# First raw-semaphore version of the fused group-norm, LIF recurrence and residual product: five engine programs over 128 steps, with an eight-slot x ring and a three-product float32r split

A Trainium2 kernel in raw Bass, reviewed for correctness before it was run.

## The reference

~~~python
import numpy as np
import jax
import jax.numpy as jnp
def _softmax(x, axis=-1):
    return jax.nn.softmax(x, axis=axis)
def _gelu(x):
    return jax.nn.gelu(x, approximate=True)
def _silu(x):
    return jax.nn.silu(x)
def _sigmoid(x):
    return jax.nn.sigmoid(x)
def _layernorm(x, axis=-1, eps=1e-5):
    m = jnp.mean(x, axis=axis, keepdims=True)
    v = jnp.var(x, axis=axis, keepdims=True)
    return (x - m) / jnp.sqrt(v + eps)
def _scatter_add(tgt, idx, src, axis=0):
    return tgt.at[idx].add(src)
def _segment_sum(src, seg, n):
    return jax.ops.segment_sum(src, seg, n)
kernel_name = 'mk_conv_preact_d1_conv_nchw8_9882b9'
def setup_inputs(seed: int = 0):
    np.random.seed(seed)
    _w = jnp.asarray
    def _rec_inputs():
        import jax
        import jax.numpy as jnp
        _gk = jax.random.key(seed)
        x = -0.000125 + 0.9999 * jax.random.normal(jax.random.fold_in(_gk, 1), (32, 8, 256, 512), jnp.float32)
        return x
    x = _rec_inputs()
    def _L0_conv_setup():
        import jax, jax.numpy as jnp
        import numpy as np
        T, B, N, D = (32, 8, 256, 512)
        TAU = 2.0
        VTH = 1.0
        ALPHA = 4.0
        def _spike(v):
            s = jax.nn.sigmoid(ALPHA * v)
            return s + jax.lax.stop_gradient((v > 0).astype(v.dtype) - s)
        key = jax.random.key(seed)
        k0, k1, k2 = jax.random.split(key, 3)
        scale = 1.0 / np.sqrt(D)
        return {'x': jax.random.normal(k0, (T, B, N, D), jnp.float32), 'tr_mx': jnp.zeros((B, N, D), jnp.float32), 'W_lif': jax.random.normal(k1, (D, D), jnp.float32) * scale, 'b_lif': jnp.zeros((D,), jnp.float32), 'W_rec': jax.random.normal(k2, (D, D), jnp.float32) * scale, 'b_rec': jnp.zeros((D,), jnp.float32)}
    _L0_conv_all = _L0_conv_setup()
    _L0_conv_in = {k: v for k, v in _L0_conv_all.items() if k in ('tr_mx', 'W_lif', 'b_lif', 'W_rec', 'b_rec', )}
    del _L0_conv_all
    return {
        "x": x,
        "L0_conv_tr_mx": _L0_conv_in["tr_mx"],
        "L0_conv_W_lif": _L0_conv_in["W_lif"],
        "L0_conv_b_lif": _L0_conv_in["b_lif"],
        "L0_conv_W_rec": _L0_conv_in["W_rec"],
        "L0_conv_b_rec": _L0_conv_in["b_rec"],
    }
def reference(x, L0_conv_tr_mx, L0_conv_W_lif, L0_conv_b_lif, L0_conv_W_rec, L0_conv_b_rec):
    import jax
    import jax.numpy as jnp
    def _L0_conv_ref(x, tr_mx, W_lif, b_lif, W_rec, b_rec):
        import jax, jax.numpy as jnp
        import numpy as np
        T, B, N, D = (32, 8, 256, 512)
        TAU = 2.0
        VTH = 1.0
        ALPHA = 4.0
        def _spike(v):
            s = jax.nn.sigmoid(ALPHA * v)
            return s + jax.lax.stop_gradient((v > 0).astype(v.dtype) - s)
        inp = jnp.einsum('tbnd,de->tbne', x, W_lif) + b_lif
        def step(mem, i_t):
            mem = mem + (i_t - mem) / TAU
            sp = _spike(mem - VTH)
            mem = mem * (1.0 - sp)
            return (mem, sp)
        _, sp_seq = jax.lax.scan(step, tr_mx, inp)
        g = x * (1.0 - sp_seq)
        rec_x = jnp.einsum('tbnd,dp->tbnp', g, W_rec) + b_rec
        return rec_x
    def _gn(v, G=4, eps=1e-5):
        B_, C_, H_, W_ = v.shape
        g = v.reshape(B_, G, C_ // G, H_, W_)
        m = jnp.mean(g, axis=(2, 3, 4), keepdims=True)
        s = jnp.var(g, axis=(2, 3, 4), keepdims=True)
        return ((g - m) / jnp.sqrt(s + eps)).reshape(v.shape)
    def _ln_c(v, eps=1e-6):
        m = jnp.mean(v, axis=1, keepdims=True)
        s = jnp.var(v, axis=1, keepdims=True)
        return (v - m) / jnp.sqrt(s + eps)
    def _ln_t(v, eps=1e-5):
        m = jnp.mean(v, axis=-1, keepdims=True)
        s = jnp.var(v, axis=-1, keepdims=True)
        return (v - m) / jnp.sqrt(s + eps)
    def _to_tokens(v):
        B_, C_, H_, W_ = v.shape
        return v.reshape(B_, C_, H_ * W_).transpose(0, 2, 1)
    def _from_tokens(t, like):
        B_, C_, H_, W_ = like.shape
        return t.transpose(0, 2, 1).reshape(B_, C_, H_, W_)
    x = x + _L0_conv_ref(_gn(x), L0_conv_tr_mx, L0_conv_W_lif, L0_conv_b_lif, L0_conv_W_rec, L0_conv_b_rec)
    return x
_drawn_inputs = setup_inputs
def setup_inputs(seed=0):
    import zlib
    import numpy as np
    out = dict(_drawn_inputs(seed))
    spreads = {'L0_conv_tr_mx': (0.0, 0.587), 'L0_conv_b_lif': (0.0, 0.1), 'L0_conv_b_rec': (0.0, 0.1)}
    factors = {}
    for name, (base, spread) in spreads.items():
        noise = np.random.default_rng([zlib.crc32(name.encode()), seed]).standard_normal(out[name].shape)
        drawn = base * np.exp(spread * noise) if base else spread * noise
        out[name] = jnp.asarray(drawn.astype(out[name].dtype))
    for name, factor in factors.items():
        out[name] = (out[name] * factor).astype(out[name].dtype)
    return out
~~~

## The kernel

A first version; none has passed the check yet.

The kernel treats each (time, group) pair as one step of 512 rows. It group-normalises the step, transposes it, multiplies by `W_lif`, advances the membrane state, gates the normalised input, multiplies by `W_rec`, and adds the result to x. Steps are software-pipelined over the five engines with hand-placed semaphores, and a rolled loop of eight steps keeps every ring index static. Both products use float32r high and low parts with three matmuls per chunk, so spike decisions stay near fp32 accuracy. The startup stages weights and initial membrane state through ring slots that x does not need yet.

~~~python
from contextlib import ExitStack
import concourse.bass as bass
from concourse import mybir
P = 128
BANK = 512
def lif_block(nc: bass.Bass, x, tr_mx, w_lif, b_lif, w_rec, b_rec, out):
    f32 = mybir.dt.float32
    f32r = mybir.dt.float32r
    ALU = mybir.AluOpType
    ACT = mybir.ActivationFunctionType
    T, B, N, D = x.shape
    GROUPS = 4
    R = B // GROUPS * N
    TPP = R // P
    C = D // P
    S = T * GROUPS
    EPS = 1e-5
    SLOTS = 8
    AHEAD = 4
    assert R == BANK and D == BANK and TPP == C == GROUPS == 4 and 2 * GROUPS == SLOTS
    x_steps = x.rearrange("t b n d -> (t b n d)").rearrange("(s p j d) -> s p j d", p=P, j=TPP, d=D)
    out_steps = out.rearrange("t b n d -> (t b n d)").rearrange("(s p j d) -> s p j d", p=P, j=TPP, d=D)
    mem_groups = tr_mx.rearrange("b n d -> (b n d)").rearrange("(g p j d) -> g p j d", p=P, j=TPP, d=D)
    w_lif_chunks = w_lif.rearrange("(k p) e -> p k e", p=P)
    w_rec_chunks = w_rec.rearrange("(k p) e -> p k e", p=P)
    with ExitStack() as ctx:
        def sb(name, shape, dt=f32):
            return ctx.enter_context(nc.sbuf_tensor(name, shape, dt))
        def pb(name):
            return ctx.enter_context(nc.psum_tensor(name, [P, BANK], f32))
        def sem(name):
            return ctx.enter_context(nc.semaphore(name))
        x_ring = [sb(f"x_ring{i}", [P, TPP, D]) for i in range(SLOTS)]
        xn = sb("xn", [P, TPP, D])
        xT = [sb(f"xT{i}", [P, 2, C, R], f32r) for i in range(2)]
        gated = [sb(f"gated{i}", [P, 2, C, R], f32r) for i in range(2)]
        state = [sb(f"state{g}", [P, C, R]) for g in range(GROUPS)]
        u_buf = [sb(f"u{i}", [P, R]) for i in range(2)]
        wl = sb("wl", [P, 2, C, D], f32r)
        wr = sb("wr", [P, 2, C, D], f32r)
        b_rec_bc = sb("b_rec_bc", [P, D])
        b_lif_col = sb("b_lif_col", [P, C])
        ident = sb("ident", [P, P])
        averaging = sb("averaging", [P, P])
        minus_half = sb("minus_half", [P, 1])
        sums = sb("sums", [P, 2])
        squares = sb("squares", [P, 2])
        neg_mean = sb("neg_mean", [P, 2])
        var_eps = sb("var_eps", [P, 2])
        rstd = sb("rstd", [P, 2])
        shift = sb("shift", [P, 2])
        tp_ps = [pb(f"tp_ps{i}") for i in range(2)]
        y_ps = [pb(f"y_ps{i}") for i in range(2)]
        r_ps = [pb(f"r_ps{i}") for i in range(2)]
        stat_ps = pb("stat_ps")
        mem_ps = pb("mem_ps")
        x_loaded = [sem(f"x_loaded{i}") for i in range(SLOTS)]
        out_stored = [sem(f"out_stored{i}") for i in range(SLOTS)]
        w_lif_loaded = sem("w_lif_loaded")
        w_rec_loaded = sem("w_rec_loaded")
        biases_loaded = sem("biases_loaded")
        mem_loaded = [sem(f"mem_loaded{g}") for g in range(GROUPS)]
        zeros_ready = sem("zeros_ready")
        ident_ready = sem("ident_ready")
        averaging_ready = sem("averaging_ready")
        half_ready = sem("half_ready")
        wl_hi_ready = sem("wl_hi_ready")
        wl_ready = sem("wl_ready")
        wr_hi_ready = sem("wr_hi_ready")
        wr_ready = sem("wr_ready")
        mem_transposed = sem("mem_transposed")
        sum_ready = sem("sum_ready")
        mean_ready = sem("mean_ready")
        neg_mean_ready = sem("neg_mean_ready")
        squares_ready = sem("squares_ready")
        var_ready = sem("var_ready")
        var_eps_ready = sem("var_eps_ready")
        rstd_ready = sem("rstd_ready")
        shift_ready = sem("shift_ready")
        xn_ready = sem("xn_ready")
        residual_ready = sem("residual_ready")
        chunk_transposed = sem("chunk_transposed")
        hi_ready = sem("hi_ready")
        lo_ready = sem("lo_ready")
        y_ready = sem("y_ready")
        u_ready = sem("u_ready")
        gated_ready = sem("gated_ready")
        reset_done = sem("reset_done")
        state_ready = sem("state_ready")
        r_ready = sem("r_ready")
        out_ready = sem("out_ready")
        block = ctx.enter_context(nc.Block())
        LOOP_FIRST = 2
        LOOP_END = (S - LOOP_FIRST) // SLOTS * SLOTS
        LAST_Q = S - LOOP_END
        def has(b, q, d):
            return not isinstance(b, int) or 0 <= b + q + d < S
        def dma_count(b, q):
            return b * (16 // SLOTS) + 16 * (q // SLOTS + 1)
        @block.sync
        def _(sp):
            def load(b, q):
                sp.dma_start(x_ring[q % SLOTS][:], x_steps[b + q]).then_inc(x_loaded[q % SLOTS], 16)
            def store(b, q):
                sp.wait_ge(out_ready, (b + q) * TPP + TPP)
                sp.dma_start(out_steps[b + q], x_ring[q % SLOTS][:]).then_inc(out_stored[q % SLOTS], 16)
            load(0, 0)
            sp.dma_start(x_ring[7][:], w_lif_chunks).then_inc(w_lif_loaded, 16)
            sp.dma_start(b_lif_col[:], b_lif.rearrange("(c p) -> p c", p=P), allow_slow_non_contiguous=True).then_inc(biases_loaded, 16)
            sp.dma_start(b_rec_bc[:], b_rec.partition_broadcast(P)).then_inc(biases_loaded, 16)
            sp.dma_start(x_ring[4][:], mem_groups[0]).then_inc(mem_loaded[0], 16)
            load(0, 1)
            sp.dma_start(x_ring[6][:], w_rec_chunks).then_inc(w_rec_loaded, 16)
            sp.dma_start(x_ring[5][:], mem_groups[1]).then_inc(mem_loaded[1], 16)
            load(0, 2)
            sp.wait_ge(wl_ready, 1)
            sp.dma_start(x_ring[7][:], mem_groups[2]).then_inc(mem_loaded[2], 16)
            sp.wait_ge(wr_ready, 1)
            sp.dma_start(x_ring[6][:], mem_groups[3]).then_inc(mem_loaded[3], 16)
            load(0, 3)
            sp.wait_ge(mem_transposed, C)
            load(0, 4)
            sp.wait_ge(mem_transposed, 2 * C)
            load(0, 5)
            store(0, 0)
            sp.wait_ge(mem_transposed, GROUPS * C)
            def step(b, q):
                if has(b, q, AHEAD):
                    sp.wait_ge(out_stored[(q + AHEAD) % SLOTS], dma_count(b, q + AHEAD - SLOTS))
                    load(b, q + AHEAD)
                store(b, q - 1)
            with sp.Fori(0, LOOP_END // SLOTS) as i:
                b = i * SLOTS
                for q in range(LOOP_FIRST, LOOP_FIRST + SLOTS):
                    step(b, q)
            for q in range(LOOP_FIRST, LAST_Q + 1):
                step(LOOP_END, q)
            for i in range(SLOTS):
                sp.wait_ge(out_stored[i], 16 * (S // SLOTS))
        @block.gpsimd
        def _(pool):
            nc.gpsimd.memset(ident[:], 0.0).then_inc(zeros_ready, 1)
            nc.gpsimd.memset(averaging[:], 1.0 / (R * D)).then_inc(averaging_ready, 1)
            nc.gpsimd.memset(minus_half[:], -0.5).then_inc(half_ready, 1)
            pool.wait_ge(zeros_ready, 1)
            nc.gpsimd.affine_select(out=ident[:], in_=ident[:], compare_op=ALU.not_equal, fill=1.0, base=0,
                                    pattern=[[-1, P]], channel_multiplier=1).then_inc(ident_ready, 1)
            pool.wait_ge(half_ready, 1)
            pool.wait_ge(biases_loaded, 32)
            def step(b, q):
                if has(b, q, 1):
                    slot = x_ring[(q + 1) % SLOTS]
                    pool.wait_ge(xn_ready, b + q + 2)
                    nc.gpsimd.tensor_tensor(slot[:], slot[:], b_rec_bc[:].unsqueeze(1).broadcast_to([P, TPP, D]),
                                            ALU.add).then_inc(residual_ready, 1)
                if has(b, q, 2):
                    par = q % 2
                    pool.wait_ge(var_eps_ready, b + q + 3)
                    nc.gpsimd.tensor_tensor(rstd[:, par:par + 1], var_eps[:, par:par + 1], minus_half[:],
                                            ALU.pow).then_inc(rstd_ready, 1)
            for q in range(-2, LOOP_FIRST):
                step(0, q)
            with pool.Fori(0, LOOP_END // SLOTS) as i:
                b = i * SLOTS
                for q in range(LOOP_FIRST, LOOP_FIRST + SLOTS):
                    step(b, q)
            for q in range(LOOP_FIRST, LAST_Q + 1):
                step(LOOP_END, q)
        @block.scalar
        def _(act):
            def hi_part(b, q, c):
                act.wait_ge(chunk_transposed, (b + q) * C + c + 1)
                nc.scalar.activation(xT[q % 2][:, 0, c, :], tp_ps[c % 2][:], ACT.Copy).then_inc(hi_ready, 1)
            def total(b, q):
                act.wait_ge(x_loaded[q % SLOTS], dma_count(b, q))
                nc.scalar.activation(xn[:], x_ring[q % SLOTS][:], ACT.Copy,
                                     accum_out=sums[:, q % 2:q % 2 + 1]).then_inc(sum_ready, 1)
            def deviations(b, q):
                par = slice(q % 2, q % 2 + 1)
                act.wait_ge(mean_ready, b + q + 1)
                nc.scalar.activation(neg_mean[:, par], stat_ps[:, 0:1], ACT.Copy, scale=-1.0).then_inc(neg_mean_ready, 1)
                act.wait_ge(neg_mean_ready, b + q + 1)
                nc.scalar.activation(xn[:], x_ring[q % SLOTS][:], ACT.Square, bias=neg_mean[:, par],
                                     accum_out=squares[:, par]).then_inc(squares_ready, 1)
            def normalise(b, q):
                par = slice(q % 2, q % 2 + 1)
                act.wait_ge(rstd_ready, b + q + 1)
                nc.scalar.activation(shift[:, par], neg_mean[:, par], ACT.Copy,
                                     scale=rstd[:, par]).then_inc(shift_ready, 1)
                act.wait_ge(shift_ready, b + q + 1)
                nc.scalar.activation(xn[:], x_ring[q % SLOTS][:], ACT.Identity, bias=shift[:, par],
                                     scale=rstd[:, par]).then_inc(xn_ready, 1)
            def halve(b, q, e):
                act.wait_ge(reset_done, (b + q) * C + e + 1)
                st = state[q % GROUPS][:, e, :]
                nc.scalar.activation(st, st, ACT.Identity, bias=b_lif_col[:, e:e + 1], scale=0.5).then_inc(state_ready, 1)
            def first_state(g):
                for e in range(C):
                    act.wait_ge(mem_transposed, g * C + e + 1)
                    nc.scalar.activation(state[g][:, e, :], mem_ps[:], ACT.Identity,
                                         bias=b_lif_col[:, e:e + 1]).then_inc(state_ready, 1)
            def step(b, q):
                if has(b, q, 1):
                    if has(b, q, -1):
                        act.wait_ge(gated_ready, (b + q) * C)
                    for c in range(C):
                        hi_part(b, q + 1, c)
                if has(b, q, 2):
                    if has(b, q, 1):
                        act.wait_ge(chunk_transposed, (b + q + 2) * C)
                    total(b, q + 2)
                if has(b, q, -1):
                    halve(b, q - 1, 0)
                    halve(b, q - 1, 1)
                if has(b, q, 2):
                    deviations(b, q + 2)
                if has(b, q, -1):
                    halve(b, q - 1, 2)
                    halve(b, q - 1, 3)
                if has(b, q, 2):
                    normalise(b, q + 2)
            step(0, -2)
            act.wait_ge(biases_loaded, 32)
            first_state(0)
            step(0, -1)
            first_state(1)
            step(0, 0)
            first_state(2)
            first_state(3)
            step(0, 1)
            with act.Fori(0, LOOP_END // SLOTS) as i:
                b = i * SLOTS
                for q in range(LOOP_FIRST, LOOP_FIRST + SLOTS):
                    step(b, q)
            for q in range(LOOP_FIRST, LAST_Q + 1):
                step(LOOP_END, q)
        @block.vector
        def _(dve):
            def split_weight(raw, parts, loaded, hi_sem, both_sem):
                dve.wait_ge(loaded, 16)
                nc.vector.tensor_copy(parts[:, 0], raw[:]).then_inc(hi_sem, 1)
                dve.wait_ge(hi_sem, 1)
                nc.vector.tensor_tensor(parts[:, 1], raw[:], parts[:, 0].bitcast(f32), ALU.subtract).then_inc(both_sem, 1)
            def lo_part(b, q, c):
                dve.wait_ge(hi_ready, (b + q) * C + c + 1)
                nc.vector.tensor_tensor(xT[q % 2][:, 1, c, :], tp_ps[c % 2][:], xT[q % 2][:, 0, c, :].bitcast(f32),
                                        ALU.subtract).then_inc(lo_ready, 1)
            def spike(b, q, e):
                n = (b + q) * C + e + 1
                u, st = u_buf[e % 2], state[q % GROUPS][:, e, :]
                dve.wait_ge(y_ready, n)
                dve.wait_ge(state_ready, n)
                nc.vector.tensor_tensor(u[:], y_ps[e % 2][:], st, ALU.add).then_inc(u_ready, 1)
                dve.wait_ge(u_ready, n)
                nc.vector.scalar_tensor_tensor(gated[q % 2][:, :, e, :], u[:].unsqueeze(1).broadcast_to([P, 2, R]), 2.0,
                                               xT[q % 2][:, :, e, :].bitcast(f32), ALU.is_le, ALU.mult).then_inc(gated_ready, 1)
                nc.vector.scalar_tensor_tensor(st, u[:], 2.0, u[:], ALU.is_le, ALU.mult).then_inc(reset_done, 1)
            def output(b, q, j):
                dve.wait_ge(r_ready, (b + q) * TPP + j + 1)
                if j == 0:
                    dve.wait_ge(residual_ready, b + q + 1)
                rows = x_ring[q % SLOTS][:, j, :]
                nc.vector.tensor_tensor(rows, r_ps[j % 2][:], rows, ALU.add).then_inc(out_ready, 1)
            def add_eps(b, q):
                dve.wait_ge(var_ready, b + q + 1)
                nc.vector.tensor_scalar(var_eps[:, q % 2:q % 2 + 1], stat_ps[:, 1:2], EPS, None,
                                        ALU.add).then_inc(var_eps_ready, 1)
            def step(b, q):
                for part in range(4):
                    if has(b, q, 1) and part < 2:
                        lo_part(b, q + 1, 2 * part)
                        lo_part(b, q + 1, 2 * part + 1)
                    if has(b, q, 0):
                        spike(b, q, part)
                    if has(b, q, 2) and part == 2:
                        add_eps(b, q + 2)
                    if has(b, q, -1):
                        output(b, q - 1, part)
            split_weight(x_ring[7], wl, w_lif_loaded, wl_hi_ready, wl_ready)
            step(0, -2)
            split_weight(x_ring[6], wr, w_rec_loaded, wr_hi_ready, wr_ready)
            for q in range(-1, LOOP_FIRST):
                step(0, q)
            with dve.Fori(0, LOOP_END // SLOTS) as i:
                b = i * SLOTS
                for q in range(LOOP_FIRST, LOOP_FIRST + SLOTS):
                    step(b, q)
            for q in range(LOOP_FIRST, LAST_Q + 1):
                step(LOOP_END, q)
        @block.tensor
        def _(pe):
            def transpose_chunk(b, q, c):
                n = (b + q) * C + c
                if c == 0:
                    pe.wait_ge(xn_ready, b + q + 1)
                if has(b, q, -1) or c >= 2:
                    pe.wait_ge(lo_ready, n - 1)
                for j in range(TPP):
                    last = nc.tensor.transpose(tp_ps[c % 2][:, j * P:(j + 1) * P], xn[:, j, c * P:(c + 1) * P], ident[:])
                last.then_inc(chunk_transposed, 1)
            def average(column, stat, done):
                nc.tensor.matmul(stat_ps[:, column:column + 1], averaging[:], stat, start=True, stop=True).then_inc(done, 1)
            def mean(b, q):
                pe.wait_ge(sum_ready, b + q + 1)
                if has(b, q, -1):
                    pe.wait_ge(var_eps_ready, b + q)
                average(0, sums[:, q % 2:q % 2 + 1], mean_ready)
            def variance(b, q):
                pe.wait_ge(squares_ready, b + q + 1)
                average(1, squares[:, q % 2:q % 2 + 1], var_ready)
            def lif_product(b, q, e):
                if e == 0:
                    pe.wait_ge(lo_ready, (b + q) * C + C)
                if has(b, q, -1) or e >= 2:
                    pe.wait_ge(u_ready, (b + q) * C + e - 1)
                hi, lo = xT[q % 2][:, 0], xT[q % 2][:, 1]
                cols = slice(e * P, (e + 1) * P)
                for k in range(C):
                    nc.tensor.matmul(y_ps[e % 2][:], wl[:, 1, k, cols], hi[:, k, :], start=k == 0, stop=False)
                    nc.tensor.matmul(y_ps[e % 2][:], wl[:, 0, k, cols], lo[:, k, :], start=False, stop=False)
                    last = nc.tensor.matmul(y_ps[e % 2][:], wl[:, 0, k, cols], hi[:, k, :], start=False, stop=k == C - 1)
                last.then_inc(y_ready, 1)
            def rec_product(b, q, j):
                if j == 0:
                    pe.wait_ge(gated_ready, (b + q) * C + C)
                if has(b, q, -1) or j >= 2:
                    pe.wait_ge(out_ready, (b + q) * TPP + j - 1)
                hi, lo = gated[q % 2][:, 0], gated[q % 2][:, 1]
                cols = slice(j * P, (j + 1) * P)
                for k in range(C):
                    nc.tensor.matmul(r_ps[j % 2][:], lo[:, k, cols], wr[:, 0, k, :], start=k == 0, stop=False)
                    nc.tensor.matmul(r_ps[j % 2][:], hi[:, k, cols], wr[:, 1, k, :], start=False, stop=False)
                    last = nc.tensor.matmul(r_ps[j % 2][:], hi[:, k, cols], wr[:, 0, k, :], start=False, stop=k == C - 1)
                last.then_inc(r_ready, 1)
            def transpose_mem(g):
                pe.wait_ge(mem_loaded[g], 16)
                for e in range(C):
                    if g or e:
                        pe.wait_ge(state_ready, g * C + e)
                    for j in range(TPP):
                        last = nc.tensor.transpose(mem_ps[:, j * P:(j + 1) * P],
                                                   x_ring[(4, 5, 7, 6)[g]][:, j, e * P:(e + 1) * P], ident[:])
                    last.then_inc(mem_transposed, 1)
            def step(b, q):
                for part in range(4):
                    if has(b, q, 1) and part < 2:
                        transpose_chunk(b, q + 1, 2 * part)
                        transpose_chunk(b, q + 1, 2 * part + 1)
                    if has(b, q, 0):
                        lif_product(b, q, part)
                    if has(b, q, 2) and part == 1:
                        mean(b, q + 2)
                    if has(b, q, 2) and part == 2:
                        variance(b, q + 2)
                    if has(b, q, -1):
                        rec_product(b, q - 1, part)
            pe.wait_ge(ident_ready, 1)
            pe.wait_ge(averaging_ready, 1)
            step(0, -2)
            transpose_mem(0)
            step(0, -1)
            transpose_mem(1)
            pe.wait_ge(wl_ready, 1)
            step(0, 0)
            transpose_mem(2)
            transpose_mem(3)
            pe.wait_ge(wr_ready, 1)
            step(0, 1)
            with pe.Fori(0, LOOP_END // SLOTS) as i:
                b = i * SLOTS
                for q in range(LOOP_FIRST, LOOP_FIRST + SLOTS):
                    step(b, q)
            for q in range(LOOP_FIRST, LAST_Q + 1):
                step(LOOP_END, q)
_INS = ["x", "L0_conv_tr_mx", "L0_conv_W_lif", "L0_conv_b_lif", "L0_conv_W_rec", "L0_conv_b_rec"]
def kernel(**inputs):
    import numpy as _np
    import concourse.bacc as _bacc
    from concourse import mybir as _mybir
    from concourse.bass_utils import run_bass_kernel_spmd as _run
    nc = _bacc.Bacc("TRN2", target_bir_lowering=False, num_devices=1)
    arrays, args = {}, []
    for name in _INS:
        a = _np.ascontiguousarray(inputs[name])
        arrays[f"in_{name}_dram"] = a
        args.append(nc.dram_tensor(f"in_{name}_dram", a.shape, _mybir.dt.from_np(a.dtype), kind="ExternalInput").ap())
    out_shape = arrays["in_x_dram"].shape
    args.append(nc.dram_tensor("out_0_dram", out_shape, _mybir.dt.float32, kind="ExternalOutput").ap())
    lif_block(nc, *args)
    r = _run(nc, [arrays], core_ids=[0])
    return r.results[0]["out_0_dram"]
~~~

## The check

The check is the build for the chip, then a run in the instruction-level simulator with its race detector on. The run must end, and the outputs must be finite and agree with the reference within bounds. The ways it can end:

A. it passes
B. a data race: two accesses to the same memory (SBUF, PSUM or DRAM) that nothing orders, a PSUM bank conflict among them
C. a semaphore race: a wait that different increments can meet, or an increment or clear that is not ordered with a wait and can change what the wait sees
D. deadlock or hang: instructions wait on each other for ever, whether the build finds the cycle, the simulator stops, or the run times out
E. NaN or inf turns up in an output or on the way
F. wrong values: finite, but they differ from the reference by more than the check allows
G. a read of memory that was never written or still holds another tile's data, or an access out of bounds
H. the build refuses the kernel: no space, an operand or instruction that the hardware rules do not allow, or a check of the builder such as low-precision accumulation
I. the chip stops the program with an error

## The review, before the run

**Trip counts.** S = 128 and LOOP_END = 120. The prologue covers steps -2..1, the loop 2..121 and the tail 122..128. The deepest look-ahead in the loop is 121 + 4 = 125, so treating every `has` as true there is right. Loads are 0..5, then 6..127. Stores are 0..127, and the final wait is 16·16 = 256 per slot.

**x_ring.**
- Load n+4 waits for store n-4 through `dma_count(b, q + AHEAD - SLOTS)`. That is 0 for step 6 and 16 for step 8, as it should be.
- Each slot has its own semaphore and never two loads in flight on it.
- Slots 7 and 6 hold weights, then membrane groups 2 and 3, after `wl_ready` and `wr_ready`.
- Slots 4 and 5 are reloaded after `mem_transposed` reaches 4 and 8. Slots 6 and 7 are reloaded after 16.
- Pool adds the bias after `xn_ready`. DVE waits for `residual_ready`, and the store waits for all four `out_ready` counts.

**xn.** It serves as scratch for the sum and the squares, then holds the result. The next `total` waits `chunk_transposed >= (b + q + 2) * C`, so PE has finished with it.

**xT and gated.** `hi_part(q+1)` waits `gated_ready >= (b+q)*C`, which covers both PE's reads and DVE's reads of step q-1. `gated[q%2]` has no direct guard. However, DVE waited `r_ready` through `output(q-2, 3)` in the step before, so every reader has finished.

**State.** `first_state` gives 16 increments and `halve` continues the same count. Spike n for step 4 needs 17, which is the first `halve`. All `first_state` calls precede any `halve` on ACT.

**PSUM.** Eight banks are used exactly.
- `tp_ps` is reused after `lo_ready >= n-1`, and `lo_part` itself waits for `hi_ready`, so the ACT and DVE reads do not overlap.
- `y_ps` is guarded by `u_ready`, `r_ps` by `out_ready`, and `mem_ps` by `state_ready`.
- In `stat_ps`, `variance` follows `squares_ready`, so the mean has been read; the next `mean` waits for `var_eps_ready`.
- Clearing written-bits over the whole bank (the Trainium skill, "PSUM — Partial Sum Buffer") does no harm, because no two accumulation groups are open in one bank.

**Same-engine reads after writes.** `u_ready`, `neg_mean_ready`, `shift_ready`, `zeros_ready` and `hi_sem` are all waited. DVE's own `lo` reaches `spike` through PE's `y_ready`. The write-after-read on `u_buf` is covered by the `u_ready` wait of the spike in between, whose increment comes after the earlier reads on DVE.

**Small statistics.** The two-column buffers are reused two steps later. `rstd` is covered by Pool's preceding `xn_ready` wait, `var_eps` by the chain through `rstd_ready`, and `sums` by `mean_ready`.

**Deadlock.** In step q, PE's `mean(q+2)` needs ACT's `total`. That needs transposes 0..3 of q+1, which PE issued earlier, with DVE's first two `lo_part` calls before its spike. `normalise(q+2)` needs Pool's `pow`, whose residual waits only on `xn(q+1)`. The startup `store(0, 0)` needs only x 0..3, all loaded by then. No cycle appears.

**Mathematics.** u = y + mem + b is twice the new membrane, so `is_le 2.0` is the complement of the spike, and `0.5*u*mask + b` is the next stored state. Row order `j*128+p` maps back to `x_ring[:, j, :]`. The group is two batches, matching `_gn`; 1/(R*D) is 2^-18 and exact. The missing lo·lo product is around fp32 rounding. A few spikes near the threshold may flip, as with any fp32 ordering.

**Initialisation.** Every PSUM column read is written first. Both biases share one semaphore, and both waits on it are for the full 32.

**Least trust.** SBUF space: the large tensors take 211,968 bytes per partition, against 208 KiB = 212,992 usable (the Trainium skill, "SBUF — State Buffer"). Eight small tensors at 32 bytes add 256, so about 768 bytes remain for anything the builder reserves. Next comes the float32r split, which needs writes to float32r tiles to round so that `lo` holds the true remainder. `pow` on GpSimd and the `Copy` with a pointer scale are smaller build risks.

A 65%, B 7%, C 3%, D 4%, E 2%, F 7%, G 2%, H 9%, I 1%
Forecast: A

## The result

The version passed the check.

## Why

The version passed, so nothing failed. No earlier try and no run with a part left out is shown. The account below rests on the code and on that one pass.

**Trip counts.** S is 128, so `LOOP_END = (S - LOOP_FIRST) // SLOTS * SLOTS` is 120. The prologue ends at step 1, the rolled loop covers 2 to 121, and the tail covers 122 to 128. The furthest step the loop names is 125, so `has` may return true for every register-based trip.

**x ring.** `sp.wait_ge(out_stored[(q + AHEAD) % SLOTS], dma_count(b, q + AHEAD - SLOTS))` makes load n wait for the store of step n-8. For load 6 the value is 0, and for load 8 it is 16. Each slot has its own load and store semaphores, with one transfer on each at a time. Without `- SLOTS`, load 6 would wait for a store that can only follow load 6, and the kernel would stop (not run).

**Borrowed slots.** Weights and membrane groups pass through slots 4 to 7. The waits on `wl_ready`, `wr_ready` and `mem_transposed` keep each refill behind the last reader.

**Membrane state.** `first_state` raises `state_ready` to 16, and each `halve` continues that count. Spike e of step q waits for `(b + q) * C + e + 1`. Step 4 therefore needs 17, which is the first `halve`.

This works because ACT runs `first_state(2)` and `first_state(3)` before `step(0, 1)`. Suppose ACT ran them after it (not run):
- `state_ready` stands at 8 when ACT enters `step(0, 1)`.
- PE comes first to the second chunk of `transpose_mem(2)`, which waits for 9. Its own `step(0, 1)` follows that.
- ACT, in `step(0, 1)`, waits in `hi_part` for chunks that PE transposes only in that later step.
- PE waits for ACT and ACT waits for PE, so both stop.

**PSUM pairs.** `pe.wait_ge(lo_ready, n - 1)` covers chunk n-2, the last user of that bank. DVE's `lo_part` follows `hi_ready`, so ACT's read is finished as well. `n - 2` would let a transpose overwrite a bank still being read (not run). `u_ready` guards `y_ps` and `out_ready` guards `r_ps` in the same way. In `stat_ps`, `mean` waits for `var_eps_ready` and `variance` for `squares_ready`, so no matmul lands while a column is still to be read.

**gated.** Its guard is indirect. DVE's `output(b, q - 1, part)` in the step before has already waited for the last `r_ready` of step q-2, and those matmuls are the buffer's readers.

**Reads after writes on one engine.** DVE waits `u_ready` and the weight `hi_sem`; ACT waits `neg_mean_ready` and `shift_ready`; Pool waits `zeros_ready`. Rewriting `u_buf` two spikes later is ordered by DVE's wait for `u_ready` in the spike between, whose increment comes after the earlier reads, and the check raised no objection.

**Values.** `u = y + mem + b` is twice the new potential, so `ALU.is_le` against 2.0 is one minus the spike. `scale=0.5` with `bias=b_lif_col` prepares the next step's sum. Row `p*4 + j` becomes column `j*128 + p`, and `cols = slice(j * P, (j + 1) * P)` returns it to `x_ring[:, j, :]`.

**What stays open.** The large tensors take 211,968 bytes per partition and the build accepted them; the room left is not shown. The pass does not show how much error remained, whether any spike flipped near the threshold, or whether three products per chunk were needed.

## On a chip

The pass leaves open whether the chip rounds float32r writes and computes float32r products and GpSimd `pow` as the simulator does, which matters because a small difference near the threshold can flip a spike. It also leaves open timing-dependent behaviour. This rests on the code; no chip run is shown.

## The review in hindsight

The forecast was right. The strongest steps were those traced through the code: the wait values 0 for load 6 and 16 for load 8, the 16 increments of `first_state` carried on by `halve`, and the tracing of `gated[q%2]` through `output(q-2, 3)` when no direct wait exists. The deadlock paragraph followed the cross-engine waits of one steady step and of the startup store, and found no cycle; it did not trace the startup order of `transpose_mem` against `first_state`, which also has to be right.

Two places were weaker. "The missing lo·lo product is around fp32 rounding" was asserted without an error estimate, and the flips it allows were not set against any bound. The SBUF sum of 211,968 bytes is right, but the 32 bytes assumed for each small tensor was an assumption, so the 768 remaining bytes were an estimate. Neither changed the outcome. The SBUF space and the float32r split were named as least trusted; the missing lo·lo term was not.

## What to carry to other kernels

In a software pipeline with hand-placed semaphores, write out each wait value for the first steps, the first reuse of every buffer and the largest look-ahead of the rolled loop. Where one semaphore counts both startup and steady-state producers, check that the program order keeps every startup increment first. Where a buffer has no wait of its own, look for a wait already passed that implies its readers are done. Give each in-flight transfer its own semaphore or wait for the full total, since the Trainium skill, "DMA: Bandwidth & Descriptors", warns that increments of two transfers sharing a semaphore can meet a partial wait early.
